# A change to a kernel

A Trainium2 kernel in raw Bass. Each change is traced through the code before it is run; then its result is given, and at the end why.

## The inputs

From the reference program:

~~~python
kernel_name = 'mk_hybrid_d1_jaxref_r8_8b4b0c'
~~~

The reference program's inputs, by name, type and shape:

~~~text
L0_attn_a_query: float32 [4, 512, 256]
L0_attn_a_key: float32 [2, 256, 256]
L0_attn_a_value: float32 [2, 256, 256]
L0_attn_a_Wqkv: float32 [768, 256]
L0_attn_a_Wproj: float32 [256, 256]
L0_attn_a_bproj: float32 [256]
L0_attn_b_Wq: float32 [256, 2048]
L0_attn_b_Wk: float32 [256, 2048]
L0_attn_b_Wv: float32 [256, 2048]
L0_attn_b_Wb: float32 [256, 16]
L0_attn_b_bb: float32 [16]
L0_attn_b_Wg: float32 [256, 2048]
L0_attn_b_Wo: float32 [2048, 256]
L0_attn_b_qconv_w: float32 [2048, 4]
L0_attn_b_qconv_b: float32 [2048]
L0_attn_b_kconv_w: float32 [2048, 4]
L0_attn_b_kconv_b: float32 [2048]
L0_attn_b_qn_w: float32 [128]
L0_attn_b_qn_b: float32 [128]
L0_attn_b_kn_w: float32 [128]
L0_attn_b_kn_b: float32 [128]
L0_ffn_w1: float32 [256, 256]
L0_ffn_w3: float32 [256, 256]
L0_ffn_w2: float32 [256, 256]
L0_ffn_wr: float32 [8, 256]
~~~

## The kernel

This version passes the check below. Parts that the changes do not touch are left out, as marked.

~~~python
from contextlib import ExitStack
import concourse.bass as bass
from concourse import mybir
F32 = mybir.dt.float32
F32R = mybir.dt.float32r
ALU = mybir.AluOpType
ACT = mybir.ActivationFunctionType
AX = mybir.AxisListType
P = 128
EPS = 1e-5
NB, SEQ, D = 4, 512, 256
KD = D // P
NT = NB * SEQ // P
TPB = SEQ // P
# ... lines 15 to 21 left out
LH, DK, TAPS = 16, 128, 4
# ... lines 23 to 29 left out
def layer_norm(nc, ctx, semaphore, tag, x_tok, ident, xn_hi, xn_lo, xt, tiles, group, xn=None):
    cols, turns = group * P, len(xt)
    def sb(name, shape):
        return ctx.enter_context(nc.sbuf_tensor(f"ln_{name}_{tag}", shape, F32))
# ... lines 34 to 42 left out
    def statistics(dve, g):
        for n in range(g * group, (g + 1) * group):
            dve.bn_stats(stats[:, n, :], x_tok[:, n, :]).then_inc(stats_done, 1)
# ... lines 46 to 51 left out
    def deviations(pool, g):
        c = slice(g * group, (g + 1) * group)
        pool.wait_ge(aggregated, (g + 1) * group)
        pool.tensor_scalar(var_eps[:, c], mean_var[:, c, 1], EPS, None, ALU.add).then_inc(eps_added, 1)
        pool.wait_ge(eps_added, g + 1)
        pool.tensor_tensor(rstd[:, c], var_eps[:, c], minus_half[:], ALU.pow).then_inc(rstd_ready, 1)
    def normalise(dve, g):
        dve.wait_ge(rstd_ready, g + 1)
        if g >= 2:
            dve.wait_ge(transposed, g - 1)
        for t in range(group):
            n = g * group + t
            dve.tensor_scalar(xn[:, g % 2, t, :], x_tok[:, n, :], mean_var[:, n, 0:1], rstd[:, n:n + 1],
                              ALU.subtract, ALU.mult).then_inc(normed, 1)
# ... lines 66 to 84 left out
    steps = Steps()
    steps.statistics, steps.normalise, steps.low_parts, steps.lo_done = statistics, normalise, low_parts, lo_done
    steps.normed = normed
    steps.constants, steps.deviations, steps.transpose, steps.high_parts = constants, deviations, transpose, high_parts
    return steps
def softmax_attention(nc, semaphore, x, w_qkv, loads, bias_rows, x_tok, xn_hi, xn_lo, ident, ctx_tok):
# ... lines 91 to 96 left out
    with ExitStack() as ctx:
        def sb(name, shape, dt=F32):
            return ctx.enter_context(nc.sbuf_tensor(name, shape, dt))
# ... lines 100 to 135 left out
        ln = layer_norm(nc, ctx, semaphore, "a", x_tok, ident, xn_hi, xn_lo, xt, NT, TPB, xn)
# ... lines 137 to 161 left out
        def _(sp):
            for b in range(NB):
                sp.dma_start(x_tok[:, b * TPB:(b + 1) * TPB, :],
# ... lines 165 to 205 left out
        def _(pool):
# ... lines 207 to 219 left out
            pool.tensor_tensor(x_tok[:], x_tok[:], bias_rows[:].unsqueeze(1).to_broadcast([P, NT, D]),
                               ALU.add).then_inc(bias_added, 1)
        @block.tensor
        def _(pe):
            def project(g, w):
                bank = first_banks[w] if g == 0 else misc
                b, m = g // KD, g % KD
                tok, ch, n = slice(b * SEQ, (b + 1) * SEQ), slice(w * D + m * P, w * D + (m + 1) * P), 0
                for k in range(KD):
                    for lhs, rhs in split_passes(w_hi[:, k, ch], w_lo[:, k, ch], xn_hi[:, k, tok], xn_lo[:, k, tok]):
                        last = pe.matmul(bank[:], lhs, rhs, start=(n == 0), stop=(n == 3 * KD - 1))
                        n += 1
                last.then_inc(proj_done, 1)
            def project_values(b, pair):
                ch = slice(2 * D, 3 * D)
                for e in range(2):
                    t = 2 * pair + e
                    tok = slice(b * SEQ + t * P, b * SEQ + (t + 1) * P)
                    n = 0
                    for k in range(KD):
                        for lhs, rhs in split_passes(xn_hi[:, k, tok], xn_lo[:, k, tok], w_hi[:, k, ch], w_lo[:, k, ch]):
                            last = pe.matmul(misc[:, e * D:(e + 1) * D], lhs, rhs, start=(n == 0), stop=(n == 3 * KD - 1))
                            n += 1
                last.then_inc(v_done, 1)
# ... lines 244 to 294 left out
            def errand(s, c):
# ... lines 296 to 306 left out
                elif c == 2 and s + 1 < groups:
# ... lines 308 to 313 left out
                    project(s + 1, 0)
                elif c == 3 and s + 1 < groups:
                    pe.wait_ge(dense_lo_done, 2 * (s + 1) + 1)
                    project(s + 1, 1)
# ... lines 318 to 329 left out
                elif c == 6 and s + 1 < groups and (s + 1) % KD == 0:
                    pe.wait_ge(ctx_done, quads * (s - 1) + 1)
                    project_values((s + 1) // KD, 0)
                elif c == 7 and s + 1 < groups and (s + 1) % KD == 0:
                    pe.wait_ge(v_copied, copied(s + 1) - 1)
                    project_values((s + 1) // KD, 1)
# ... lines 336 to 339 left out
            project(0, 0)
            project(0, 1)
            ln.transpose(pe, 1)
            project_values(0, 0)
# ... lines 344 to 346 left out
            project_values(0, 1)
# ... lines 348 to 431 left out
        def _(dve):
# ... lines 433 to 450 left out
            def normalise(q):
                dve.wait_ge(ctx_t_done, q + 1)
                view = misc[:].rearrange("p (t h e) -> p h t e", t=TPB, h=4)
                dve.reciprocal(rden[:, q % 2, :, :], view[:, :, :, HN]).then_inc(rden_done, 1)
                dve.wait_ge(rden_done, q + 1)
                dve.tensor_tensor(ctx_tok[:, :, :, q * HN:(q + 1) * HN], view[:, :, :, 0:HN],
                                  rden[:, q % 2, :, :].unsqueeze(3).to_broadcast([P, 4, TPB, HN]),
                                  ALU.mult).then_inc(ctx_done, 1)
# ... lines 459 to 462 left out
            ln.normalise(dve, 0)
# ... lines 464 to 466 left out
            ln.normalise(dve, 1)
# ... lines 468 to 472 left out
            ln.normalise(dve, 2)
            ln.normalise(dve, 3)
            ln.low_parts(dve, 2)
            ln.low_parts(dve, 3)
            for s in range(groups + 1):
                for c in range(chunks):
# ... lines 479 to 483 left out
                    if c == 1 and s >= 2:
                        normalise(quads * (s - 1) - 1)
# ... lines 486 to 489 left out
                    if c == 5 and s >= 1:
                        normalise(quads * (s - 1))
            normalise(groups * quads - 1)
def project_context(nc, semaphore, w, ctx_tok, ident, x_tok):
    with ExitStack() as ctx:
# ... lines 495 to 499 left out
        w_hi_ready, w_lo_ready, turned_done, hi_done, lo_done, acc_done, added = (
# ... lines 501 to 504 left out
        def _(pe):
# ... lines 506 to 514 left out
            for b in range(NB):
# ... lines 516 to 520 left out
                for half in range(2):
                    n = 2 * b + half
                    if n >= 4:
                        pe.wait_ge(added, n - 3)
# ... lines 525 to 542 left out
        def _(dve):
# ... lines 544 to 551 left out
            for b in range(NB):
                if b + 1 < NB:
                    low_parts(b + 1)
                for half in range(2):
# ... lines 556 to 558 left out
                    dve.tensor_tensor(x_tok[:, t:t + 2, :], acc[n % 4][:], x_tok[:, t:t + 2, :],
                                      ALU.add).then_inc(added, 1)
def norm_and_ffn(nc, semaphore, tag, weights, xn_hi, xn_lo, ident, x_tok, w_in=None, ahead=None, out=None):
    w_in_hi, w_in_lo, w3, w2 = weights
    with ExitStack() as ctx:
        def sb(name, shape, dt=F32):
            return ctx.enter_context(nc.sbuf_tensor(f"f_{name}_{tag}", shape, dt))
# ... lines 566 to 595 left out
        ln = layer_norm(nc, ctx, semaphore, tag, x_tok, ident, xn_hi, xn_lo, xt, NT, TPB)
# ... lines 597 to 604 left out
        def _(sp):
# ... lines 606 to 608 left out
            if out is not None:
                tokens = out.rearrange("b (t p) d -> p (b t) d", p=P)
                sp.dma_start(tokens[:, 1:, :], x_tok[:, 1:, :]).then_inc(stored, 16)
                sp.dma_start(tokens[NE:, 0, :], x_tok[NE:, 0, :]).then_inc(stored, 16)
                sp.wait_ge(rows_added, 1)
                sp.dma_start(tokens[0:NE, 0, :], x_tok[0:NE, 0, :]).then_inc(stored, 16)
# ... lines 615 to 727 left out
        def _(dve):
# ... lines 729 to 736 left out
            for g in range(NB):
                ln.normalise(dve, g)
# ... lines 739 to 746 left out
            step = 1
            wide = [P, NT, NE]
            for pick in range(2):
                src = logits if pick == 0 else masked
                dve.wait_ge(route, step)
                dve.tensor_reduce(top[:, pick, :], src[:], AX.X, ALU.max).then_inc(route, 1)
                dve.wait_ge(route, step + 1)
                dve.tensor_tensor(same[:], src[:], top[:, pick, :].unsqueeze(2).to_broadcast(wide),
                                  ALU.is_equal).then_inc(route, 1)
                dve.wait_ge(route, step + 2)
                dve.tensor_tensor(ranked[:], same[:], rank[:].unsqueeze(1).to_broadcast(wide),
                                  ALU.mult).then_inc(route, 1)
                dve.wait_ge(route, step + 3)
                dve.tensor_reduce(first[:, pick, :], ranked[:], AX.X, ALU.max).then_inc(route, 1)
                dve.wait_ge(route, step + 4)
                dve.tensor_tensor(chosen[:, pick, :, :], ranked[:], first[:, pick, :].unsqueeze(2).to_broadcast(wide),
                                  ALU.is_equal).then_inc(route, 1)
                step += 5
                if pick == 0:
                    dve.wait_ge(route, step)
                    dve.scalar_tensor_tensor(masked[:], chosen[:, 0, :, :], -3.0e38, logits[:],
                                             ALU.mult, ALU.add).then_inc(route, 1)
                    step += 1
            dve.wait_ge(route, step)
            dve.tensor_tensor(gap[:], top[:, 1, :], top[:, 0, :], ALU.subtract).then_inc(gap_ready, 1)
            dve.wait_ge(ratio_ready, 1)
            dve.tensor_scalar(total[:], ratio[:], 1.0, None, ALU.add).then_inc(route, 1)
            dve.wait_ge(route, step + 1)
            dve.reciprocal(weight[:, 0, :], total[:]).then_inc(route, 1)
            dve.wait_ge(route, step + 2)
            dve.tensor_tensor(weight[:, 1, :], ratio[:], weight[:, 0, :], ALU.mult).then_inc(route, 1)
            dve.wait_ge(route, step + 3)
            for pick in range(2):
                dve.tensor_tensor(gates[:, pick, :, :], chosen[:, pick, :, :],
                                  weight[:, pick, :].unsqueeze(2).to_broadcast(wide), ALU.mult).then_inc(route, 1)
            dve.wait_ge(route, step + 5)
            dve.tensor_tensor(gates[:, 2, :, :], gates[:, 0, :, :], gates[:, 1, :, :], ALU.add).then_inc(gates_ready, 1)
# ... lines 784 to 788 left out
            dve.tensor_tensor(x_tok[0:NE, 0, :], rows[:, 0:D], x_tok[0:NE, 0, :], ALU.add).then_inc(rows_added, 1)
def norm_and_decay(nc, semaphore, w_beta, bias, xn_hi, xn_lo, ident, x_tok, beta_tok, keep_rows):
    with ExitStack() as ctx:
        def sb(name, shape, dt=F32):
            return ctx.enter_context(nc.sbuf_tensor(f"d_{name}", shape, dt))
# ... lines 794 to 803 left out
        ln = layer_norm(nc, ctx, semaphore, "c", x_tok, ident, xn_hi, xn_lo, xt, 1, 1)
# ... lines 805 to 854 left out
        def _(dve):
# ... lines 856 to 858 left out
            ln.normalise(dve, 0)
            ln.low_parts(dve, 0)
            for i, b in enumerate(order):
                dve.wait_ge(beta_done, i + 1)
                dve.tensor_scalar(keep[:, b, 0:SEQ], beta_rows[:, b, :], -1.0, 1.0, ALU.mult, ALU.add).then_inc(kept, 1)
# ... lines 864 to 866 left out
                dve.tensor_tensor_scan(keep[:, b, SEQ:], keep[:, b, HALF:SEQ], zeros[:], 1.0, ALU.mult,
                                       ALU.add).then_inc(keep_done, 1)
            dve.wait_ge(turned_done, NB)
            dve.tensor_copy(beta_tok[:], turned[:]).then_inc(copied, 1)
def split_head_weights(pool, w_raw, w_hi, w_lo, part, hi_done, count, ready):
    pool.tensor_scalar(w_hi[:, :, part, :], w_raw[:, :, part, :], 1.0, 0.0, ALU.mult, ALU.add).then_inc(hi_done, 1)
# ... lines 873 to 875 left out
def first_head_weights(semaphore, w_raw, w_hi, w_lo, wo_hi, wo_lo, wo_raw, w_heads, others):
    loaded, constants_loaded, hi_done, ready, wo_hi_done, wo_ready = (semaphore(n) for n in (
# ... lines 878 to 883 left out
    def split(pool):
        pool.wait_ge(loaded, 16)
        for part in range(4):
            split_head_weights(pool, w_raw, w_hi, w_lo, part, hi_done, part + 1, ready)
        pool.wait_ge(ready, 4)
        pool.wait_ge(constants_loaded, 16 * len(others))
        pool.tensor_scalar(wo_hi[:], wo_raw[:], 1.0, 0.0, ALU.mult, ALU.add).then_inc(wo_hi_done, 1)
        pool.wait_ge(wo_hi_done, 1)
        pool.tensor_tensor(wo_lo[:], wo_raw[:], f32(wo_hi[:]), ALU.subtract).then_inc(wo_ready, 1)
        pool.wait_ge(wo_ready, 1)
    steps = Steps()
    steps.load, steps.split = load, split
    return steps
def linear_attention(nc, semaphore, head_weights, w_heads, wo, par, norm, k_norm, xn_hi, xn_lo, ident, beta_tok, keep_rows, x_tok):
    PAIRS, BODY = LH // 2, 2 * NB
    UNITS = PAIRS * BODY
    PAIR = 2 * DK
    WIDTH = [HALF - i * P % HALF for i in range(TPB)]
    START = [0, 2 * HALF, HALF, 2 * HALF + P]
    CAUSAL = sum(WIDTH)
    FIRST = HALF // P
    with ExitStack() as ctx:
        def sb(name, shape, dt=F32):
            return ctx.enter_context(nc.sbuf_tensor(f"l_{name}", shape, dt))
        def psum(name, shape=(P, SEQ)):
            return ctx.enter_context(nc.psum_tensor(f"l_{name}", list(shape), F32))
        def sem(name):
            return semaphore(f"l_{name}")
        Q, K, G, V = range(4)
# ... lines 913 to 919 stand in the diff
        stats = sb("stats", [P, 2, 2 * TPB, 6])
        small = sb("small", [P, 8, 2 * TPB])
        scale = sb("scale", [P, 2, 2 * TPB])
        shift = sb("shift", [P, 2, 2 * TPB])
        normed = sb("normed", [P, 2, TPB, DK])
        qk = sb("qk", [P, 2, 2, SEQ])
        k_tok = sb("k_tok", [P, 2, FIRST, DK])
        q_late = sb("q_late", [P, 4, HALF])
        state = sb("state", [P, 2, DK])
        decay = sb("decay", [P, CAUSAL])
        masked = sb("masked", [P, 2, CAUSAL])
        gate = sb("gate", [P, 4, SEQ])
        values = sb("values", [P, 2, TPB, PAIR])
        gated_hi = sb("gated_hi", [P, 4, SEQ], F32R)
        gated_lo = sb("gated_lo", [P, 4, SEQ], F32R)
        gated = sb("gated", [P, 2, SEQ])
        proj_q, proj_k, proj_gv, turn_q, turn_k, score_a, score_b, outp = (psum(n) for n in (
            "proj_q", "proj_k", "proj_gv", "turn_q", "turn_k", "score_a", "score_b", "outp"))
        proj = (proj_q, proj_k)
        turn = (turn_q, turn_k)
        w_loaded, consts_set, w_hi_done, w_ready = (sem(n) for n in (
            "w_loaded", "consts_set", "w_hi_done", "w_ready"))
        keep_loaded = [sem(f"keep_loaded{i}") for i in range(4)]
        q_proj, k_proj, g_proj, v_proj = (sem(n) for n in ("q_proj", "k_proj", "g_proj", "v_proj"))
        q_tap, k_tap, q_step, k_step, q_conv, k_conv = (sem(n) for n in (
            "q_tap", "k_tap", "q_step", "k_step", "q_conv", "k_conv"))
        q_act, k_act, gate_act = (sem(n) for n in ("q_act", "k_act", "gate_act"))
        turned, stats_done, norm_done, returned, qk_ready = (
            (sem(f"{n}_q"), sem(f"{n}_k")) for n in ("turned", "stats_done", "norm_done", "returned", "qk_ready"))
        stat_step, scales_ready = (sem(n) for n in ("stat_step", "scales_ready"))
        score_a_done, score_b_done = (sem(n) for n in ("score_a_done", "score_b_done"))
        decay_done, masked_a, masked_b = (sem(n) for n in ("decay_done", "masked_a", "masked_b"))
        k_scaled, k_shifted, k_decayed, q_decayed, state_done = (sem(n) for n in (
            "k_scaled", "k_shifted", "k_decayed", "q_decayed", "state_done"))
        values_done, read_out, gated_done, gated_hi_done, gated_lo_done, out_done, added = (sem(n) for n in (
            "values_done", "read_out", "gated_done", "gated_hi_done", "gated_lo_done", "out_done", "added"))
# ... lines 956 to 958 left out
        def wait(eng, semaphore, count):
            if not isinstance(count, int) or count > 0:
                eng.wait_ge(semaphore, count)
        def wait_apart(eng, semaphore, count):
            wait(eng, semaphore, count)
            eng.nop(nofuse=True)
        def keep_count(pair, k, lag):
            return 16 * (2 * (pair if k >= lag else pair - 1) + (k - lag) % BODY // 4 + 1)
        def has(u, lag):
            return not isinstance(u, int) or 0 <= u - lag < UNITS
        def steps(eng, step, lags, last_apart=False):
            for k in range(BODY):
                step(0, k, k)
            with eng.Fori(1, PAIRS - 1 if last_apart else PAIRS) as pair:
                for k in range(BODY):
                    step(pair, k, pair * BODY + k)
            if last_apart:
                for k in range(BODY):
                    step(PAIRS - 1, k, (PAIRS - 1) * BODY + k)
            for k in range(lags):
                step(PAIRS, k, UNITS + k)
        @block.sync
        def _(sp):
            def step(pair, k, u):
                wait(sp, decay_done, u - 3)
                wait(sp, q_decayed, u - 3)
                b, e = k // 2, k % 2
                row = keep_rows[bass.ds(2 * pair + e, 1), b, :]
                sp.dma_start(keep[:, k % 4, :], row.to_broadcast([P, SEQ + HALF])).then_inc(keep_loaded[k % 4], 16)
                if k == 1 and not (isinstance(pair, int) and pair + 1 >= PAIRS):
                    wait(sp, w_ready, 4 * pair)
                    sp.dma_start(w_raw[:], w_heads[bass.ds(pair + 1, 1)]).then_inc(w_loaded, 16)
            steps(sp, step, 0, last_apart=True)
# ... lines 992 to 998 stand in the diff
                i = k % 2
                st = stats[:, i]
                for w in range(2):
                    wait(pool, stats_done[w], v + 1)
                    wait(pool, norm_done[w], v - 1)
# ... lines 1004 to 1018 stand in the diff
            def late_rows(v, k, rows_in):
                m, r = k % 2, k % 4
                wide = [P, FIRST, DK]
                wait(pool, norm_done[1], v + 1)
                wait(pool, score_b_done, v - 1)
                pool.tensor_tensor(k_tok[:, m], normed[:, 1, 0:FIRST, :],
                                   k_norm[:, 0, :].unsqueeze(1).to_broadcast(wide), ALU.mult).then_inc(k_scaled, 1)
                wait(pool, keep_loaded[r], rows_in)
                wait(pool, qk_ready[0], v + 1)
                wait(pool, read_out, v - 3)
                pool.tensor_tensor(q_late[:, r, :], qk[:, 0, m, HALF:], keep[:, r, SEQ:],
                                   ALU.mult).then_inc(q_decayed, 1)
                wait(pool, k_scaled, v + 1)
                pool.tensor_tensor(k_tok[:, m], k_tok[:, m],
                                   k_norm[:, 1, :].unsqueeze(1).to_broadcast(wide), ALU.add).then_inc(k_shifted, 1)
            def decayed(v, k):
                m = k % 2
                wide = [P, FIRST, DK]
                wait(pool, k_shifted, v + 1)
                wait_apart(pool, decay_done, v + 1)
                ends = decay[:, HALF - 1:START[1] + P:START[1] + P - HALF]
                pool.tensor_tensor(k_tok[:, m], k_tok[:, m], ends.unsqueeze(2).to_broadcast(wide),
                                   ALU.mult).then_inc(k_decayed, 1)
            def low_weights(pair, part):
                wait(pool, w_hi_done, 4 * (pair - 1) + part + 1)
                pool.tensor_tensor(w_lo[:, :, part, :], w_raw[:, :, part, :], f32(w_hi[:, :, part, :]),
                                   ALU.subtract).then_inc(w_ready, 1)
            def gated_low(v, k):
# ... lines 1047 to 1053 stand in the diff
                    decayed(u - 2, (k - 2) % BODY)
                if k == 0 and has(u, 0) and not (isinstance(pair, int) and pair == 0):
                    low_weights(pair, G)
                if has(u, 4):
                    gated_low(u - 4, (k - 4) % BODY)
                if has(u, 1):
                    scales(u - 1, (k - 1) % BODY)
                if k == 0 and has(u, 0) and not (isinstance(pair, int) and pair == 0):
                    low_weights(pair, V)
                if k == BODY - 1 and not (isinstance(pair, int) and pair + 1 >= PAIRS):
                    low_weights(pair + 1, Q)
                    low_weights(pair + 1, K)
            steps(pool, step, 4, last_apart=True)
        @block.tensor
        def _(pe):
            def project(out, part, k):
                b, e = k // 2, k % 2
                tok, ch, j = slice(b * SEQ, (b + 1) * SEQ), slice(e * DK, (e + 1) * DK), 0
                for kd in range(KD):
                    for lhs, rhs in split_passes(w_hi[:, kd, part, ch], w_lo[:, kd, part, ch],
                                                 xn_hi[:, kd, tok], xn_lo[:, kd, tok]):
                        last = pe.matmul(out[:], lhs, rhs, start=(j == 0), stop=(j == 3 * KD - 1))
                        j += 1
                return last
            def project_values(k):
                b, half = k // 2, k % 2
                for t in range(2):
                    n = b * TPB + half * 2 + t
                    tok, j = slice(n * P, (n + 1) * P), 0
                    for kd in range(KD):
                        for lhs, rhs in split_passes(xn_hi[:, kd, tok], xn_lo[:, kd, tok],
                                                     w_hi[:, kd, V, :], w_lo[:, kd, V, :]):
                            last = pe.matmul(proj_gv[:, t * PAIR:(t + 1) * PAIR], lhs, rhs,
                                             start=(j == 0), stop=(j == 3 * KD - 1))
                            j += 1
                return last
            def score(out, at, i, par_):
                return pe.matmul(out[:, at:at + WIDTH[i]], qk[:, 1, par_, i * P:(i + 1) * P],
                                 qk[:, 0, par_, i * P:i * P + WIDTH[i]], start=True, stop=True)
            def turn_tokens(v, k, w):
                wait(pe, act_sem[w], v + 1)
                wait(pe, qk_ready[w], v)
                for t in range(TPB):
                    last = pe.transpose(turn[w][:, t * P:(t + 1) * P], conv[:, w, k % 2, t * P:(t + 1) * P], ident[:])
                last.then_inc(turned[w], 1)
            def turn_back(v, w):
                wait(pe, norm_done[w], v + 1)
                for t in range(TPB):
# ... lines 1102 to 1111 stand in the diff
                        project(proj[w], w, k).then_inc(proj_sem[w], 1)
# ... lines 1113 to 1123 stand in the diff
                        wait(pe, qk_ready[w], v + 1)
                    wait(pe, masked_a, v)
                    score(score_a, 0, 0, m)
                    score(score_a, HALF, 2, m).then_inc(score_a_done, 1)
                    wait(pe, masked_b, v)
                    wait(pe, state_done, v)
                    score(score_b, 0, 1, m)
                    score(score_b, P, 3, m)
                    wait(pe, k_decayed, v + 1)
                    kk = (k - 2) % BODY
                    wait(pe, values_done, v + 1 - kk % 2)
                    for i in range(FIRST):
                        last = pe.matmul(score_b[:, 2 * P:2 * P + DK], k_tok[:, m, i, :],
                                         values[:, kk // 2 % 2, i, kk % 2 * DK:(kk % 2 + 1) * DK],
                                         start=(i == 0), stop=(i == FIRST - 1))
                    last.then_inc(score_b_done, 1)
                if has(u, 3):
                    v, kk = u - 3, (k - 3) % BODY
                    m, e, c = kk % 2, kk % 2, kk // 2
                    wait(pe, masked_b, v + 1)
                    wait(pe, state_done, v + 1)
                    wait(pe, q_decayed, v + 1)
                    wait(pe, values_done, v + 2 - kk % 2)
                    wait(pe, added, v - 2)
                    for i in (3, 2, None, 1, 0):
                        if i is None:
                            pe.matmul(outp[:, HALF:SEQ], state[:, m, :], q_late[:, kk % 4, :], start=False, stop=False,
                                      skip_group_check=True)
                        else:
                            last = pe.matmul(outp[:, i * P:i * P + WIDTH[i]], values[:, c % 2, i, e * DK:(e + 1) * DK],
                                             masked[:, m, START[i]:START[i] + WIDTH[i]],
                                             start=(i == TPB - 1), stop=(i == 0), skip_group_check=True)
# ... lines 1156 to 1164 stand in the diff
                    wait(pe, gated_done, min(v + 3, UNITS) if isinstance(v, int) else v + 3)
                    wait(pe, gated_lo_done, v + 2 - kk % 2)
                    wait(pe, added, v)
                    head = 2 * (pair if k >= 5 else pair - 1)
                    for t in range(2):
                        tok, j = slice((half * 2 + t) * P, (half * 2 + t + 1) * P), 0
                        for e in range(2):
                            r = (2 * w + e) % 4
                            for lhs, rhs in split_passes(gated_hi[:, r, tok], gated_lo[:, r, tok],
                                                         wo_hi[:, head_of(head, e), :], wo_lo[:, head_of(head, e), :]):
# ... lines 1175 to 1180 stand in the diff
        @block.scalar
        def _(act):
            def tap(pair, k, u, w):
                h, m = 2 * pair + k % 2, k % 2
                wait(act, proj_sem[w], u + 1)
                wait_apart(act, turned[w], u - 1)
                act.activation(conv[:, w, m, :], proj[w][:], ACT.Copy,
                               scale=par[:, h, (w + 1) * TAPS - 1:(w + 1) * TAPS]).then_inc(tap_sem[w], 1)
            def silu(pair, k, u, w):
                h, m = 2 * pair + k % 2, k % 2
                wait_apart(act, conv_sem[w], u + 1)
                act.activation(conv[:, w, m, :], conv[:, w, m, :], ACT.Silu,
                               bias=par[:, h, 2 * TAPS + w:2 * TAPS + w + 1]).then_inc(act_sem[w], 1)
            def normalise(v, k, w):
                m = k % 2
                wait(act, scales_ready, 2 * v + 2)
                wait(act, returned[w], v)
                if w == 1:
                    wait(act, k_scaled, v)
                for t in range(TPB):
                    j = w * TPB + t
                    last = act.activation(normed[:, w, t, :], turn[w][:, t * P:(t + 1) * P], ACT.Identity,
                                          scale=scale[:, m, j:j + 1], bias=shift[:, m, j:j + 1])
                last.then_inc(norm_done[w], 1)
            def high_weights(u, part):
                wait(act, (q_proj, k_proj, g_proj, v_proj)[part], u + 1)
                act.activation(w_hi[:, :, part, :], w_raw[:, :, part, :], ACT.Copy).then_inc(w_hi_done, 1)
            def norm_affine(v, k, w):
                m = k % 2
                wait(act, returned[w], v + 1)
                wait(act, score_b_done, v - 1)
                if w == 0:
                    wait(act, q_decayed, v - 1)
                act.activation(qk[:, w, m, :], turn[w][:], ACT.Identity, scale=norm[:, 2 * w:2 * w + 1],
                               bias=norm[:, 2 * w + 1:2 * w + 2]).then_inc(qk_ready[w], 1)
            def gated_high(v, k):
                wait(act, gated_done, v + 1)
                wait(act, out_done, v - 2 - k % 2)
                act.activation(gated_hi[:, k % 4, :], gated[:, k % 2, :], ACT.Copy).then_inc(gated_hi_done, 1)
            def step(pair, k, u):
                before = (u - 1, (k - 1) % BODY)
# ... lines 1222 to 1253 stand in the diff
            steps(act, step, 4, last_apart=True)
        @block.vector
        def _(dve):
            def convolve(pair, k, u, w, s):
                h, m = 2 * pair + k % 2, k % 2
                if s == 1:
                    wait(dve, tap_sem[w], u + 1)
                else:
                    wait(dve, step_sem[w], 2 * u + s - 1)
                tap = w * TAPS + TAPS - 1 - s
                ins = dve.scalar_tensor_tensor(conv[:, w, m, s:], proj[w][:, 0:SEQ - s], par[:, h, tap:tap + 1],
                                               conv[:, w, m, s:], ALU.mult, ALU.add)
                ins.then_inc(conv_sem[w] if s == TAPS - 1 else step_sem[w], 1)
            def mask(score, v, k, at, n):
                return dve.tensor_tensor(masked[:, k % 2, at:at + n], score[:, 0:n], decay[:, at:at + n], ALU.mult)
            def scan(r, tiles):
                for i in tiles:
                    last = dve.tensor_tensor_scan(decay[:, START[i]:START[i] + WIDTH[i]], keep[:, r, i * P:i * P + WIDTH[i]],
# ... lines 1272 to 1284 stand in the diff
                if has(u, 1):
                    v, m = u - 1, (k - 1) % 2
                    for w in range(2):
                        wait(dve, turned[w], v + 1)
                        wait(dve, scales_ready, 2 * (v - 1))
                        for t in range(TPB):
                            last = dve.bn_stats(stats[:, m, w * TPB + t, :], turn[w][:, t * P:(t + 1) * P])
                        last.then_inc(stats_done[w], 1)
                if has(u, 0):
# ... lines 1294 to 1299 stand in the diff
                    wait(dve, decay_done, v + 1)
                    wait(dve, read_out, v - 1)
                    wait(dve, score_a_done, v + 1)
# ... lines 1303 to 1314 stand in the diff
                    wait(dve, v_proj, u + 1)
                    wait(dve, read_out, u - half - 2)
                    dve.tensor_tensor(
                        values[:, b % 2, 2 * half:2 * half + 2, :].rearrange("p t (e c) -> p t e c", e=2),
# ... lines 1319 to 1332 stand in the diff
    def semaphore(name):
        held.append(nc.alloc_semaphore(name))
        return held[-1]
    with ExitStack() as ctx:
        def sb(name, shape, dt=F32, scope=ctx):
            return scope.enter_context(nc.sbuf_tensor(name, shape, dt))
        x_tok = sb("x_tok", [P, NT, D])
        ident = sb("ident", [P, P])
        xn_hi = sb("xn_hi", [P, KD, NB * SEQ], F32R)
        xn_lo = sb("xn_lo", [P, KD, NB * SEQ], F32R)
        ffn = (sb("w_in_hi", [P, KD, D + NE], F32R), sb("w_in_lo", [P, KD, D + NE], F32R), sb("w3", [P, KD, D]),
               sb("w2", [P, KD, D]))
        beta_w = sb("beta_w", [P, KD, LH])
        beta_bias = sb("beta_bias", [LH, 1])
        with ExitStack() as first:
            proj_w = sb("proj_w", [P, KD, D], scope=first)
            bias_rows = sb("bias_rows", [P, D], scope=first)
            ctx_tok = sb("ctx_tok", [P, NB, TPB, D], scope=first)
            loads = ((proj_w[:], w_proj), (bias_rows[:], b_proj.to_broadcast([P, D])), (ffn[3][:], w_out),
                     (ffn[2][:], w_mid), (beta_w[:], w_beta), (beta_bias[:], b_beta))
            softmax_attention(nc, semaphore, x, w_qkv, loads, bias_rows, x_tok, xn_hi, xn_lo, ident, ctx_tok)
            project_context(nc, semaphore, proj_w, ctx_tok, ident, x_tok)
        with ExitStack() as second:
            head_weights = (sb("head_raw", [P, KD, 4, 2 * DK], scope=second),
                            sb("head_hi", [P, KD, 4, 2 * DK], F32R, second),
                            sb("head_lo", [P, KD, 4, 2 * DK], F32R, second))
            wo = sb("wo_hi", [P, LH, D], F32R, second), sb("wo_lo", [P, LH, D], F32R, second)
            k_norm = sb("k_norm", [P, 2, DK], scope=second)
            par = sb("par", [P, LH, 2 * (TAPS + 1)], scope=second)
            norm = sb("norm", [P, 4], scope=second)
            beta_tok = sb("beta_tok", [P, NT, LH], scope=second)
            with nc.sbuf_tensor("wo_raw", [P, LH, D], F32) as wo_raw:
                ahead = first_head_weights(semaphore, *head_weights, *wo, wo_raw, w_heads,
                                           ((par[:], params), (norm[:], norms),
                                            (k_norm[:], k_norms.to_broadcast([P, 2, DK])), (wo_raw[:], w_o)))
                norm_and_ffn(nc, semaphore, "b", ffn, xn_hi, xn_lo, ident, x_tok, w_in, ahead)
# ... lines 1369 to 1371 left out
            norm_and_decay(nc, semaphore, beta_w, beta_bias, xn_hi, xn_lo, ident, x_tok, beta_tok, keep_rows)
            linear_attention(nc, semaphore, head_weights, w_heads, wo, par, norm, k_norm, xn_hi, xn_lo, ident, beta_tok,
                             keep_rows, x_tok)
        norm_and_ffn(nc, semaphore, "d", ffn, xn_hi, xn_lo, ident, x_tok, out=out)
def kernel(**inputs):
# ... lines 1377 to 1385 left out
    heads = np.stack([a[f"L0_attn_b_W{n}"].reshape(KD, P, LH // 2, 2 * DK) for n in "qkgv"], axis=3)
    taps = [a[f"L0_attn_b_{n}conv_w"].reshape(LH, DK, TAPS) for n in "qk"]
    biases = [a[f"L0_attn_b_{n}conv_b"].reshape(LH, DK, 1) for n in "qk"]
# ... lines 1389 to 1411 left out
~~~

## The check

Each version is built for the chip and then run in the instruction-level simulator with its race detector on. The run must end, and the outputs must be finite and agree with the reference within bounds. A version can fail by a data race, a semaphore race, a deadlock, NaN or inf, wrong values, a read of memory that it has not written, or a refusal by the build. The simulator fills memory that was never written with NaN and refuses most reads of bytes that still belong to an earlier tile. The race detector takes semaphore waits and drains, with what follows from them, as order. Queue order serves between TensorE's matmuls and transposes, except in the row-tile case below; on another engine it does not order a compute instruction's write after an earlier compute instruction's read, whatever the distance. It also counts as data races, when nothing orders them, two engines on one PSUM bank and 32-partition quadrant, reads included; two matmuls from different row tiles of one tiling mode into one bank and quadrant; and two Pool instructions in which different Q7 cores both read or both write the same 16 partitions, the cores being counted from each operand's start partition. A wait on an engine's compute instruction covers its earlier compute instructions. Most reads of SBUF or PSUM bytes last written under another tensor's name are refused, padding included.

## Change 1, to the kernel above

~~~diff
--- before.py
+++ after.py
@@ -913,7 +913,6 @@
         w_raw, w_hi, w_lo = head_weights
         wo_hi, wo_lo = wo
         minus_half = sb("minus_half", [P, 2 * TPB])
-        quarter = sb("quarter", [P, 2 * TPB])
         diag = sb("diag", [P, SEQ])
         keep = sb("keep", [P, 4, SEQ + HALF])
         conv = sb("conv", [P, 2, 2, SEQ])
@@ -992,7 +991,9 @@
         @block.gpsimd
         def _(pool):
             pool.memset(minus_half[:], -0.5).then_inc(consts_set, 1)
-            pool.memset(quarter[:], 0.25).then_inc(consts_set, 1)
+            gains = norm[:].rearrange("p (w c) -> p w c", c=2)[:, :, 0]
+            pool.tensor_scalar(gains, gains, 2.0, 0.0, ALU.mult, ALU.add).then_inc(consts_set, 1)
+            pool.tensor_scalar(k_norm[:, 0, :], k_norm[:, 0, :], 2.0, 0.0, ALU.mult, ALU.add).then_inc(consts_set, 1)
             pool.memset(diag[:, P:], 0.0).then_inc(consts_set, 1)
             pool.tensor_copy(diag[:, 0:P], ident[:]).then_inc(consts_set, 1)
             def scales(v, k):
@@ -1004,15 +1005,13 @@
                 pool.tensor_tensor(small[:, 1, :], st[:, :, 1], st[:, :, 4], ALU.subtract)
                 pool.tensor_tensor(small[:, 2, :], st[:, :, 2], st[:, :, 5], ALU.add).then_inc(stat_step, 1)
                 pool.tensor_tensor(small[:, 0, :], st[:, :, 1], st[:, :, 4], ALU.add)
-                wait(pool, stat_step, 4 * v + 1)
+                wait(pool, stat_step, 3 * v + 1)
                 pool.tensor_tensor(small[:, 3, :], small[:, 1, :], small[:, 1, :], ALU.mult)
-                pool.tensor_scalar(small[:, 4, :], small[:, 2, :], 1.0 / DK, EPS, ALU.mult, ALU.add).then_inc(stat_step, 1)
-                wait(pool, stat_step, 4 * v + 2)
-                pool.tensor_tensor(small[:, 6, :], small[:, 3, :], quarter[:], ALU.mult).then_inc(stat_step, 1)
+                pool.tensor_scalar(small[:, 4, :], small[:, 2, :], 4.0 / DK, 4 * EPS, ALU.mult, ALU.add).then_inc(stat_step, 1)
                 pool.tensor_scalar(small[:, 5, :], small[:, 0, :], -0.5, 0.0, ALU.mult, ALU.add)
-                wait(pool, stat_step, 4 * v + 3)
-                pool.tensor_tensor(small[:, 7, :], small[:, 6, :], small[:, 4, :], ALU.add).then_inc(stat_step, 1)
-                wait(pool, stat_step, 4 * v + 4)
+                wait(pool, stat_step, 3 * v + 2)
+                pool.tensor_tensor(small[:, 7, :], small[:, 3, :], small[:, 4, :], ALU.add).then_inc(stat_step, 1)
+                wait(pool, stat_step, 3 * v + 3)
                 pool.tensor_tensor(scale[:, i, :], small[:, 7, :], minus_half[:], ALU.pow).then_inc(scales_ready, 1)
                 wait(pool, scales_ready, 2 * v + 1)
                 pool.tensor_tensor(shift[:, i, :], small[:, 5, :], scale[:, i, :], ALU.mult).then_inc(scales_ready, 1)
@@ -1047,7 +1046,7 @@
                 wait(pool, gated_hi_done, v + 1)
                 pool.tensor_tensor(gated_lo[:, k % 4, :], gated[:, k % 2, :], f32(gated_hi[:, k % 4, :]),
                                    ALU.subtract).then_inc(gated_lo_done, 1)
-            pool.wait_ge(consts_set, 4)
+            pool.wait_ge(consts_set, 5)
             def step(pair, k, u):
                 if has(u, 2):
                     late_rows(u - 2, (k - 2) % BODY, keep_count(pair, k, 2))
@@ -1102,10 +1101,11 @@
                     last = pe.transpose(turn[w][:, t * P:(t + 1) * P], normed[:, w, t, :], ident[:])
                 last.then_inc(returned[w], 1)
             def step(pair, k, u):
-                for w in range(2):
-                    if has(u, 2):
+                if has(u, 2):
+                    for w in range(2):
                         turn_back(u - 2, w)
-                    if has(u, 0):
+                if has(u, 0):
+                    for w in range(2):
                         if k == 0:
                             wait(pe, w_ready, 4 * (pair - 1) + w + 1)
                         wait(pe, conv_sem[w], u)
@@ -1113,11 +1113,6 @@
                 if has(u, 1):
                     for w in range(2):
                         turn_tokens(u - 1, (k - 1) % BODY, w)
-                if has(u, 0):
-                    if k == 0:
-                        wait(pe, w_ready, 4 * (pair - 1) + G + 1)
-                    wait(pe, values_done, u)
-                    project(proj_gv, G, k).then_inc(g_proj, 1)
                 if has(u, 2):
                     v, m = u - 2, k % 2
                     for w in range(2):
@@ -1156,9 +1151,9 @@
                     last.then_inc(read_out, 1)
                 if has(u, 0):
                     if k == 0:
-                        wait(pe, w_ready, 4 * (pair - 1) + V + 1)
-                    wait(pe, gate_act, u + 1)
-                    project_values(k).then_inc(v_proj, 1)
+                        wait(pe, w_ready, 4 * (pair - 1) + G + 1)
+                    wait(pe, values_done, u)
+                    project(proj_gv, G, k).then_inc(g_proj, 1)
                 if has(u, 5):
                     v, kk = u - 5, (k - 5) % BODY
                     w, half = kk // 2, kk % 2
@@ -1175,6 +1170,11 @@
                                 last = pe.matmul(outp[:, t * D:(t + 1) * D], lhs, rhs, start=(j == 0), stop=(j == 5))
                                 j += 1
                     last.then_inc(out_done, 1)
+                if has(u, 0):
+                    if k == 0:
+                        wait(pe, w_ready, 4 * (pair - 1) + V + 1)
+                    wait(pe, gate_act, u + 1)
+                    project_values(k).then_inc(v_proj, 1)
             def head_of(head, e):
                 return head + e
             steps(pe, step, 6)
@@ -1222,32 +1222,34 @@
                 new_weights = k == BODY - 1 and not (isinstance(pair, int) and pair + 1 >= PAIRS)
                 if has(u, 2):
                     norm_affine(u - 2, (k - 2) % BODY, 0)
-                if has(u, 4):
-                    gated_high(u - 4, (k - 4) % BODY)
                 if has(u, 0):
                     tap(pair, k, u, 0)
                 if has(u, 2):
                     norm_affine(u - 2, (k - 2) % BODY, 1)
                 if has(u, 0):
                     tap(pair, k, u, 1)
+                if has(u, 4):
+                    gated_high(u - 4, (k - 4) % BODY)
                 if new_weights:
                     wait(act, w_loaded, 16 * (pair + 1))
                     for part in (Q, K):
                         high_weights(u, part)
                 if has(u, 0):
+                    silu(pair, k, u, 0)
                     wait(act, g_proj, u + 1)
                     wait(act, gated_done, u - 3)
                     act.activation(gate[:, k % 4, :], proj_gv[:], ACT.Silu).then_inc(gate_act, 1)
-                    silu(pair, k, u, 0)
-                    silu(pair, k, u, 1)
                 if has(u, 1):
                     normalise(*before, 0)
-                    normalise(*before, 1)
                 if has(u, 2):
                     v = u - 2
                     wait(act, masked_b, v + 1)
                     wait(act, read_out, v - 1)
                     act.activation(state[:, k % 2, :], score_b[:, 2 * P:2 * P + DK], ACT.Copy).then_inc(state_done, 1)
+                if has(u, 1):
+                    normalise(*before, 1)
+                if has(u, 0):
+                    silu(pair, k, u, 1)
                 if new_weights:
                     for part in (G, V):
                         high_weights(u, part)
@@ -1272,13 +1274,6 @@
                                                   diag[:, 0:WIDTH[i]], 0.0, ALU.mult, ALU.add)
                 return last
             def step(pair, k, u):
-                if has(u, 6):
-                    v, kk = u - 6, (k - 6) % BODY
-                    n = (kk // 2) * TPB + 2 * (kk % 2)
-                    wait(dve, out_done, v + 1)
-                    wait(dve, added, v - 2)
-                    dve.tensor_tensor(x_tok[:, n:n + 2, :], outp[:].rearrange("p (t d) -> p t d", t=2),
-                                      x_tok[:, n:n + 2, :], ALU.add).then_inc(added, 1)
                 if has(u, 0):
                     convolve(pair, k, u, 0, 1)
                     convolve(pair, k, u, 0, 2)
@@ -1294,6 +1289,13 @@
                     convolve(pair, k, u, 0, 3)
                     convolve(pair, k, u, 1, 1)
                     convolve(pair, k, u, 1, 2)
+                if has(u, 3):
+                    v, r = u - 3, (k - 3) % 4
+                    wait(dve, read_out, v + 1)
+                    wait(dve, gate_act, v + 1)
+                    wait(dve, gated_lo_done, v - 1)
+                    dve.tensor_tensor(gated[:, r % 2, :], outp[:], gate[:, r, :], ALU.mult).then_inc(gated_done, 1)
+                if has(u, 0):
                     convolve(pair, k, u, 1, 3)
                 if has(u, 2):
                     v = u - 2
@@ -1303,12 +1305,12 @@
                     mask(score_a, v, k, 0, 512).then_inc(masked_a, 1)
                     wait(dve, score_b_done, v + 1)
                     mask(score_b, v, k, SEQ, CAUSAL - SEQ).then_inc(masked_b, 1)
-                if has(u, 3):
-                    v, r = u - 3, (k - 3) % 4
-                    wait(dve, read_out, v + 1)
-                    wait(dve, gate_act, v + 1)
-                    wait(dve, gated_lo_done, v - 1)
-                    dve.tensor_tensor(gated[:, r % 2, :], outp[:], gate[:, r, :], ALU.mult).then_inc(gated_done, 1)
+                if has(u, 1):
+                    v, kk = u - 1, (k - 1) % BODY
+                    wait(dve, keep_loaded[kk % 4], keep_count(pair, k, 1))
+                    wait(dve, masked_b, v)
+                    wait(dve, k_decayed, v)
+                    scan(kk % 4, range(TPB)).then_inc(decay_done, 1)
                 if has(u, 0):
                     b, half = k // 2, k % 2
                     n = b * TPB + 2 * half
@@ -1319,14 +1321,15 @@
                         proj_gv[:].rearrange("p (t e c) -> p t e c", t=2, e=2),
                         beta_tok[:, n:n + 2, bass.ds(2 * pair, 2)].unsqueeze(3).to_broadcast([P, 2, 2, DK]),
                         ALU.mult).then_inc(values_done, 1)
-                if has(u, 1):
-                    v, kk = u - 1, (k - 1) % BODY
-                    wait(dve, keep_loaded[kk % 4], keep_count(pair, k, 1))
-                    wait(dve, masked_b, v)
-                    wait(dve, k_decayed, v)
-                    scan(kk % 4, range(TPB)).then_inc(decay_done, 1)
-            dve.wait_ge(consts_set, 4)
-            steps(dve, step, 7, last_apart=True)
+                if has(u, 5):
+                    v, kk = u - 5, (k - 5) % BODY
+                    n = (kk // 2) * TPB + 2 * (kk % 2)
+                    wait(dve, out_done, v + 1)
+                    wait(dve, added, v - 2)
+                    dve.tensor_tensor(x_tok[:, n:n + 2, :], outp[:].rearrange("p (t d) -> p t d", t=2),
+                                      x_tok[:, n:n + 2, :], ALU.add).then_inc(added, 1)
+            dve.wait_ge(consts_set, 5)
+            steps(dve, step, 6, last_apart=True)
 def build(nc, x, w_qkv, w_proj, b_proj, w_in, w_mid, w_out, w_beta, b_beta, w_heads, w_o, params, norms, k_norms, out):
     keep_rows = nc.dram_tensor("keep_rows", [LH, NB, SEQ + HALF], F32, kind="Internal").ap()
     held = []
~~~

### Trace

**1. The hunks in order.**
- H1: `quarter` is removed.
- H2: two Pool in-place doublings are added: `norm` columns 0 and 2, and `k_norm[:, 0, :]`. `consts_set` gets 5 increments in place of 4.
- H3: in `scales`, `stat_step` falls from 4 to 3 per unit. `small[:, 6]` is gone, and `small[:, 4]` uses 4.0 / DK and 4 * EPS.
- H4: the Pool wait on `consts_set` becomes 5.
- H5 to H8: on TensorE both `turn_back` calls precede both Q/K projections, the G projection goes after the read-out, and `project_values` goes after the output projection.
- H9: on ScalarE `gated_high`, the silus, `normalise` and the state copy are reordered.
- H10 to H13: on VectorE the `gated` product comes earlier, the scan comes before `values`, and the `x_tok` add has lag 5 with 6 tail steps.

**2. Constants.** The increments are minus_half, gains, k_norm, memset and copy, which makes 5; Pool and VectorE both wait for 5. Could ScalarE read `norm` before it is doubled? `norm_affine` waits `returned[w]`, which needs `norm_done`, which needs `scales_ready`, which Pool increments only after `pool.wait_ge(consts_set, 5)`. `late_rows` on Pool also follows that wait. The loads of both tensors were waited for by `pool.wait_ge(constants_loaded, 16 * len(others))` in an earlier phase. The view of `norm` is [P, 2] with step 2 in SBUF and is legal for Pool.

**3. Arithmetic.** Before, small7 = M2/DK + EPS + d²/4. Now it is 4·M2/DK + 4·EPS + d², exactly four times as much. The power -0.5 gives half the scale, and shift = small5 · scale is halved with it. The gains for q, k and `k_norm` row 0 are doubled, while biases are not touched. The values agree.

**4. `scales`, count by count.** For v = 0 the Pool queue holds:
- small1;
- small2, increment to 1;
- small0;
- wait 1;
- small3, reads small1;
- small4, reads small2, increment to 2;
- small5, reads small0;
- wait 2;
- small7, increment to 3;
- wait 3;
- scale;
- wait `scales_ready` 1;
- shift.

The counts close: v = 1 starts at 3 and waits 4, 5, 6, and unit v = 63 waits 190, 191, 192.

Is each read covered? small1 and small2 are covered by wait 3v + 1. small7 reads small3 and small4 after wait 3v + 2. shift reads small5, which precedes small7, so wait 3v + 3 covers it. small5 reads small0, and small0 is issued after small2, whose increment is what wait 3v + 1 sees. That wait covers small2 and earlier only. The next increment after small0 is small4's, and its wait, 3v + 2, now stands after small5.

**5. Does another line order small0 before small5?** Previously `wait(pool, stat_step, 4 * v + 2)` stood between small4 and small5, and covered small0 as an earlier Pool instruction. Its removal along with small6 took this cover away. Between small0 and small5 stand only wait 3v + 1, small3 and small4. The waits of `stats_done` and `norm_done` are before small1, so they cannot cover it. The Pool writes `small[:, 0, :]` and reads it back with queue order alone, at a distance of two instructions. The Trainium skill's GPSIMD page says completion does not hold back the next Pool instruction. Here each Q7 core reads only its own partitions, so the chip might well return right values; but the check takes waits and drains as order. The printed code elsewhere waits even with another instruction between: `k_scaled` around `q_late` in `late_rows`. This occurs at the first unit, v = 0, on every schedule.

**6. TensorE order against deadlock.** In step u, `turn_back(u-2)` needs `normalise(u-2)` from ScalarE step u-1. `turn_tokens(u-1)` needs silu(u-1), now last in ScalarE step u-1. Before that silu stand state(u-3), needing `masked_b` from VectorE step u-1, and normalise(u-2, 1), needing Pool's scales(u-2). These need TensorE step u-1 only. VectorE's convolve(1, 3) of step u now follows gated(u-3), which needs read_out(u-3) from TensorE step u; that needs state_done(u-3) from ScalarE step u-1 and `added` ≥ u-5 from VectorE step u-1. There is no cycle.

**7. The rest of the step.** G projects after `values_done` ≥ u. ScalarE's gate waits `g_proj` u+1, and V waits `gate_act` u+1, so the `proj_gv` bank alternates cleanly. The output projection waits `gated_done` ≥ u-2, made by VectorE earlier in step u, and `gated_lo_done` from Pool step u, which rests on `gated_high(u-4)`, itself before the gate. VectorE's values(u) comes after it, followed by add(u-5), which needs `out_done` ≥ u-4. TensorE's next read-out waits `added` ≥ u-4, exactly that add.

**8. Scan and gate buffers.** scan(u-1) waits `masked_b` ≥ u-1, given by mask(u-2) earlier in the same step, and `k_decayed` ≥ u-1 from Pool step u. Pool's decayed(u-2) needs `decay_done` ≥ u-1, from the previous VectorE step. `gate[:, k % 4]` waits `gated_done` ≥ u-3, so gated(u-4) has read it. The state copy keeps its `masked_b` and `read_out` waits.

**9. Tail and weights.** With 6 tail steps u reaches UNITS + 5, and the last add is at u = 63 + 5 = UNITS + 4, so it is reached. At k = 0 G waits for the third and V for the fourth `w_ready` of the pair, in Pool's order. Lines around the Q/K projections are left out but only regrouped.

**10. Weighing.** The reordering and the factor of two close. The one open access is small5's read of small0, whose covering wait was moved past it. It is met at v = 0, before any output. The doubt left is whether the detector treats a Pool read after a write two instructions back as ordered; the rules printed name only waits and drains for this engine. The forecast is a data race on `small[:, 0, :]`.

Verdict before the run: it fails with a data race (chance of passing: 20 in 100).

### Result

The version failed with a data race.

~~~text
RaceCondition: Single-core race (core 0)
READ(l_small) without proper synchronization with prior op WRITE(l_small) which is Pool instruction #66, but this READ is only synchronized with Pool instructions through #65.
Prior Instruction I-4425 :  PL TensorTensor out=[dt.float32@l_small_set:[[64, 128], [1, 8]]] in=[dt.float32@l_stats_set+1:[[96, 128], [6, 8]], dt.float32@l_stats_set+4:[[96, 128], [6, 8]]] op=AluOpType.add 
Current Instruction I-4429 :  PL TensorScalarPtr out=[dt.float32@l_small_set+40:[[64, 128], [1, 8]]] in=[dt.float32@l_small_set:[[64, 128], [1, 8]], -0.5, 0] op0=AluOpType.mult reverse0=False op1=AluOpType.add reverse1=False apply_transpose=False is_tensor_scalar_addr=False is_scalar_tensor_tensor=False is_tensor_tensor_scan=False negate_second_output=False 
~~~

## Trying a fix

Steps 4 and 5 found this fault. Prior I-4425, Pool #66, writes `small[:, 0, :]`; current I-4429 is small5, its output at offset 40. Coverage through #65 is small2's, from wait 3v + 1. Placing small5 after wait 3v + 2 lets small4's increment cover small0.

~~~diff
--- before.py
+++ after.py
@@ -1009,6 +1009,6 @@
                 pool.tensor_tensor(small[:, 3, :], small[:, 1, :], small[:, 1, :], ALU.mult)
                 pool.tensor_scalar(small[:, 4, :], small[:, 2, :], 4.0 / DK, 4 * EPS, ALU.mult, ALU.add).then_inc(stat_step, 1)
+                wait(pool, stat_step, 3 * v + 2)
                 pool.tensor_scalar(small[:, 5, :], small[:, 0, :], -0.5, 0.0, ALU.mult, ALU.add)
-                wait(pool, stat_step, 3 * v + 2)
                 pool.tensor_tensor(small[:, 7, :], small[:, 3, :], small[:, 4, :], ALU.add).then_inc(stat_step, 1)
                 wait(pool, stat_step, 3 * v + 3)
~~~

Wait 3v + 2 covers small4 and so small0 before it. small5 still precedes small7, whose increment wait 3v + 3 takes before the shift reads small5. No count changes, and the next unit's small0 is written after that wait too. The remaining risk is a second fault in the reordered TensorE, ScalarE and VectorE steps, which the early stop hid; their printed counts close, so a pass is likely. Chance of passing: 88 in 100.

The patched version passed the check.

The run confirms that moving the `small[:, 5, :]` line below wait 3v + 2 cures the fault with no new wait or count; it was not run on a chip. It also shows that the check finds no second fault of the kind that the forecast allowed for, though no run tested each reordering hunk alone. What is given up is small5's freedom to be issued before small4 completes. Issuing the `small[:, 0, :]` add above the `small[:, 2, :]` add should also do, untested.

## Why change 1 failed

The rule is the check's: waits and drains order a Pool read after a write, and a wait covers an engine's instructions only up to the one whose increment it counts. Before the change `wait(pool, stat_step, 4 * v + 2)` stood above the read and protected it.

For a chip, the Trainium skill's GPSIMD page warns about reads of partitions that a different core wrote. Here the operands all span 128 partitions, so each core reads what it wrote itself, three compute instructions earlier. By the same page, a core starts the next instruction only when it has finished its share of the one before, so harm is unlikely; no run on a chip tested it.

The trace in hindsight. The forecast of the trace was right, for the real cause, and step 5 decided it. One miscount stands in step 10's "two instructions back", and step 5's "at a distance of two instructions" is loose in the same way: two compute instructions stand between, so the write is the third back. The result settles step 10's doubt about the detector. Steps 3 and 4 hold, among their counts 190, 191, 192 for v = 63. The patched version keeps the reordering and the doubled gains, and its pass agrees with steps 6 to 8. Step 9 calls the lines around the Q/K projections left out, which is wrong: the kernel and the diff together print all of them, and they show only the regrouping. Step 6 calls the silu last in ScalarE's step; at `k == BODY - 1` before the last pair, `high_weights` for G and V still follows it, which does not change the conclusion.

To carry over. When a step and its wait are dropped from a chain on an engine other than TensorE, list every read and write that the wait covered. Check that each later access that conflicts with one of them is still ordered after it, for instance by a wait whose increment is on it or on a later compute instruction of its engine.
